# A change to a kernel

A Trainium2 kernel in raw Bass. Each change is traced through the code before it is run; then its result is given, and at the end why.

## The inputs

The reference program's inputs, by name, type and shape:

~~~text
L0_attn_x: float32 [4, 1024, 256]
L0_attn_conv_w: float32 [256, 1, 4]
L0_attn_conv_b: float32 [256]
L0_attn_Win: float32 [256, 80]
L0_attn_b_in: float32 [80]
L0_attn_Wout: float32 [16, 256]
L0_attn_b_out: float32 [256]
L0_attn_A_log: float32 [16]
L0_ffn_gate_w: float32 [8, 256]
L0_ffn_gate_b: float32 [8]
L0_ffn_w1: float32 [8, 256, 1024]
L0_ffn_b1: float32 [8, 1024]
L0_ffn_w2: float32 [8, 1024, 256]
L0_ffn_b2: float32 [8, 256]
L1_attn_a: float32 [64, 64]
L1_attn_b: float32 [64, 64]
L1_attn_c: float32 [64, 64]
L1_ffn_w_gate: float32 [704, 256]
L1_ffn_w_up: float32 [704, 256]
L1_ffn_w_down: float32 [256, 704]
~~~

## The kernel

This version passes the check below. Parts that the changes do not touch are left out, as marked.

~~~python
from contextlib import ExitStack
import concourse.bass as bass
from concourse import mybir
F32 = mybir.dt.float32
I32 = mybir.dt.int32
U32 = mybir.dt.uint32
ALU = mybir.AluOpType
ACT = mybir.ActivationFunctionType
AX_X = mybir.AxisListType.X
P = 128
B, L, D = 4, 1024, 256
TB = L // P
NT = B * TB
KT = D // P
# ... lines 15 to 18 left out
E = 8
H = 1024
HT = H // P
SLOT_TILES = 2 * NT + E - 1
TAB = SLOT_TILES + 2
# ... lines 24 to 34 stand in the diff
FHALF = FI // 2
FT = -(-FI // P)
# ... lines 37 to 40 left out
def build(nc, x, conv_w, conv_b, Win, b_in, Wout, b_out, A_log, gate_w, gate_b, w1, b1, w2, b2,
          ka, kb, kc, w_gate, w_up, w_down, out):
    ctx = ExitStack()
    with ctx:
        def sb(name, shape, dt=F32):
            return ctx.enter_context(nc.sbuf_tensor(name, shape, dt))
        def sem(name):
# ... lines 48 to 61 stand in the diff
        mv = sb("mv", [P, NT, 2])
        ve = sb("ve", [P, NT])
        rstd = sb("rstd", [P, NT])
        stats = sb("stats", [P, 4, 6])
        neghalf = sb("neghalf", [P, 4])
        kseq = sb("kseq", [NK, P + KSEQ])
        kprod = sb("kprod", [NK, LAG, KD])
        a_lag = sb("a_lag", [NK, LAG, KD + 1])
        b1T = sb("b1T", [P, E * HT])
        table_id = sb("table_id", [P, TAB], I32)
        table_gate = sb("table_gate", [P, TAB])
        tile_expert = sb("tile_expert", [1, TAB], I32)
        gather_ids = [sb(f"gather_ids{s}", [P, 1], I32) for s in range(2)]
        scatter_ids = [sb(f"scatter_ids{s}", [P, 1], I32) for s in range(2)]
        def carve(region, at, *shape):
            n = 1
            for s in shape:
                n *= s
            v = region[:, at[0]:at[0] + n]
            at[0] += n
            if len(shape) > 1:
                names = "abcdef"[:len(shape)]
                v = v.rearrange("p (" + " ".join(names) + ") -> p " + " ".join(names),
                                **dict(zip(names, shape)))
            return v
        at = [0]
# ... lines 88 to 94 left out
        at = [0]
# ... lines 96 to 99 left out
        at = [0]
        s_na, s_e, s_l, s_dA, s_Ab, s_Q, s_t1, s_t2 = [carve(W2, at, NT, NS) for _ in range(8)]
        at = [0]
        scanA = carve(R, at, L)
# ... lines 104 to 118 left out
        gwr = carve(R, at, D)
        gwT = carve(R, at, KT, E)
# ... lines 121 to 126 stand in the diff
        ksum = carve(R, at, 8)
        kones = carve(R, at, P)
        kanorm = carve(R, at, KD)
        kmask = carve(R, at, 1)
        zero_rows = carve(R, at, D)
# ... lines 132 to 138 stand in the diff
        r_s = carve(R, at, 2, NT)
        r_hi = carve(R, at, 2, NT)
        r_lo = carve(R, at, 2, NT)
        r_gate = carve(R, at, 2, NT)
        r_first = carve(R, at, E)
        r_tok = carve(R, at, NT)
        r_reset = carve(R, at, E, NT)
        r_ones = carve(R, at, P)
        r_e = carve(R, at, 4, E)
# ... lines 148 to 159 stand in the diff
        hq = [carve(W1, at, FI) for _ in range(2)]
        hqT = carve(W1, at, FT, P)
        hq_w, hq_m = [[carve(W1, at, FI) for _ in range(2)] for _ in range(2)]
        qx_w, qx_m = [[carve(W1, at, D) for _ in range(2)] for _ in range(2)]
        hq_scale = [carve(W1, at, FI // FB) for _ in range(2)]
        qx_scale = [carve(W1, at, D // FB) for _ in range(2)]
        hq_inv, qx_inv = carve(W1, at, FI // FB), carve(W1, at, D // FB)
        mv3, mv4 = [[carve(W1, at, 2) for _ in range(2)] for _ in range(2)]
        ve3, ve4 = [[carve(W1, at, 1) for _ in range(2)] for _ in range(2)]
        rs3, rs4 = [[carve(W1, at, 1) for _ in range(2)] for _ in range(2)]
        nb3, nb4 = [[carve(W1, at, 1) for _ in range(2)] for _ in range(2)]
        st3, st4 = carve(W1, at, 6), carve(W1, at, 6)
        assert at[0] <= E * KT * H
        at = [0]
        wgu = [carve(W2, at, FT, D) for _ in range(2)]
        wdn = carve(W2, at, KT, FI)
# ... lines 176 to 183 stand in the diff
        def s(name):
            if name not in S:
                S[name] = sem(name)
            return S[name]
# ... lines 188 to 190 left out
        DVE_CREDITS = ("y_biased", "conv_read0", "conv_read1", "k_step")
        @block.sync
# ... lines 193 to 211 stand in the diff
            sp.dma_start(b1r[0:E * HT, :], b1.rearrange("e (q p) -> (e q) p", p=P)).then_inc(s("late_in"), 16)
            sp.wait_ge(s("wo_zero"), 1)
            for b in range(B):
# ... lines 215 to 220 left out
            for e in range(E):
                sp.dma_start(W1[:, e * KT * H:(e + 1) * KT * H].rearrange("p (k n) -> p k n", k=KT),
                             w1[e].rearrange("(k p) n -> p k n", p=P)).then_inc(s("w1_in"), 16)
            sp.wait_ge(s("abc_ready"), 3)
            for e in range(E):
                sp.dma_start(W2[:, e * HT * D:(e + 1) * HT * D].rearrange("p (k n) -> p k n", k=HT),
                             w2[e].rearrange("(k p) n -> p k n", p=P)).then_inc(s("w2_in"), 16)
            for g in range(NT // 4):
                sp.wait_ge(s("x1_ready"), g + 1)
                sp.dma_start(x1_tiles[:, 4 * g:4 * g + 4, :], X[:, 4 * g:4 * g + 4, :]).then_inc(s("x1_stored"), 16)
                sp.dma_start(x2_tiles[:, 4 * g:4 * g + 4, :], X[:, 4 * g:4 * g + 4, :]).then_inc(s("x1_stored"), 16)
# ... lines 232 to 239 stand in the diff
                             ).then_inc(s("wq_in"), 16)
                sp.dma_start(wgu[m][0:FLAST, FT - 1, :], w[(FT - 1) * P:FI, :]).then_inc(s("wq_in"), 16)
            sp.dma_start(wdn, w_down.rearrange("(r p) n -> p r n", p=P)).then_inc(s("wq_in"), 16)
            sp.wait_ge(s("scattered0"), 16 * (SLOT_TILES // 2 + 1))
# ... lines 244 to 253 stand in the diff
                    sp.dma_start(strip[m].unsqueeze(1),
                                 strips[bass.ds(h0 + TRING + m, 1)].rearrange("h p n -> p h n")).then_inc(s(f"strip_in{m}"), 16)
            with sp.Fori(0, NT) as i:
                sp.wait_ge(s("rows_done"), i + 1)
                sp.dma_start(out_tiles[:, bass.ds(i, 1), :], X[:, bass.ds(i, 1), :]).then_inc(s("stored"), 16)
            sp.wait_ge(s("stored"), 16 * NT)
        @block.gpsimd
        def _(pool):
            pool.sem_inc(s("y_free"), 2)
            nc.gpsimd.memset(ident[:, :], 0.0).then_inc(s("pool_step"), 1)
            nc.gpsimd.memset(before, 1.0).then_inc(s("pool_step"), 1)
            nc.gpsimd.memset(xT[:, :, :, 0:1], 0.0).then_inc(s("padded"), 1)
            nc.gpsimd.memset(xT[:, :, :, L + 1:L + 4], 0.0).then_inc(s("padded"), 1)
            nc.gpsimd.memset(xc[:, :, :, L - 1:L], 0.0).then_inc(s("padded"), 1)
            pool.wait_ge(s("pool_step"), 2)
            nc.gpsimd.affine_select(out=ident[:, :], in_=ident[:, :], compare_op=ALU.not_equal, fill=1.0, base=0,
                                    pattern=[[-1, P]], channel_multiplier=1).then_inc(s("pool_consts"), 1)
            nc.gpsimd.affine_select(out=before, in_=before, compare_op=ALU.is_gt, fill=0.0, base=0,
                                    pattern=[[1, P]], channel_multiplier=-1).then_inc(s("pool_consts"), 1)
            nc.gpsimd.iota(iota[:, :], pattern=[[1, P]], base=0, channel_multiplier=0,
# ... lines 274 to 282 left out
            nc.gpsimd.memset(kseq[:, 0:P], 0.0).then_inc(s("pool_consts"), 1)
# ... lines 284 to 299 left out
            def gather(t, k, own):
                nc.gpsimd.tensor_copy(gather_ids[k][:, :], table_id[:, bass.ds(t, 1)]).then_inc(s("gather_copied"), 1)
                pool.wait_ge(s("gather_copied"), own)
                pool.sem_inc(s("pool_passed"), 1)
                pool.indirect_dma_start(out=xg[k], out_offset=None, in_=x1_rows,
                                        in_offset=bass.IndirectOffsetOnAxis(ap=gather_ids[k][:, :].bitcast(U32), axis=0)
                                        ).then_inc(s(f"gathered{k}"), 16)
            def scatter(t, k):
                pool.wait_ge(s("y_ready"), t + 1)
                nc.gpsimd.tensor_copy(scatter_ids[k][:, :], table_id[:, bass.ds(t, 1)]).then_inc(s("scatter_copied"), 1)
                pool.wait_ge(s("scatter_copied"), t + 1)
                pool.sem_inc(s("pool_passed"), 1)
# ... lines 312 to 317 stand in the diff
                gather(k, k, k + 1)
            pool.wait_ge(s("xg_used"), 1)
            gather(2, 0, 3)
            with pool.Fori(0, SLOT_TILES - 2, 2) as t2:
                for k in range(2):
# ... lines 323 to 327 left out
                    pool.sem_inc(s("y_free"), 1)
            scatter(SLOT_TILES - 1, 0)
            pool.wait_ge(s("gathered0"), 16 * (SLOT_TILES // 2 + 2))
            pool.wait_ge(s("scattered0"), 16 * (SLOT_TILES // 2 + 1))
            nc.gpsimd.memset(flip, 0.0).then_inc(s("pool_step"), 1)
# ... lines 333 to 339 left out
            steps = {"n": 0, "base": 0}
            POOL_LINKS = 4
            def link(ins):
                steps["n"] += 1
                ins.then_inc(s("pool_link"), 1)
                pool.wait_ge(s("pool_link"), steps["base"] + steps["n"])
            def root(i, k, var, used, ve_, mv_, rs_, nb_, done):
# ... lines 347 to 350 left out
                pool.sem_inc(s("pool_passed"), 1)
                nc.gpsimd.tensor_scalar(nb_[k], rs_[k], mv_[k][:, 0:1], -1.0, ALU.mult, ALU.mult).then_inc(s(done), 1)
            def root3(i, k):
                root(i, k, "ln3_var", "ln3_applied", ve3, mv3, rs3, nb3, "ln3_root")
            def root4(i, k):
                root(i, k, "ln4_var", "rows_done", ve4, mv4, rs4, nb4, "ln4_root")
# ... lines 357 to 361 left out
            def round_x(i, k):
                pool.wait_ge(s("qx_summed"), i + 1)
                if not isinstance(i, int) or i > 1:
                    pool.wait_ge(s("qx_transposed"), i - 1)
                rounded(qx[k], qx_w[k], qx_m[k], qx_scale[k], D).then_inc(s("qx_ready"), 1)
# ... lines 367 to 386 stand in the diff
                for k in range(2):
                    tile(i2 + k, k)
            assert steps["n"] - before_loop == 2 * POOL_LINKS
# ... lines 390 to 395 stand in the diff
            for name in ACT_CREDITS:
                act.sem_inc(s(name), 1)
# ... lines 398 to 400 left out
            for b in range(B):
# ... lines 402 to 404 left out
                for jj in range(TB // 2):
                    act.wait_ge(s("x_transposed"), b * (TB // 2) + jj + 1)
                    nc.scalar.copy(xT[:, m, :, 1 + 256 * jj:257 + 256 * jj],
                                   bank(jj % 2).rearrange("p (k n) -> p k n", k=KT)).then_inc(s("xT_ready"), 1)
                act.wait_ge(s("xT_ready"), (b + 1) * (TB // 2))
                if b >= 2:
                    act.wait_ge(s("proj_done"), b - 1)
                for k in range(KT):
                    nc.scalar.activation(xc[:, m, k, 0:L - 1], xT[:, m, k, 0:L - 1], ACT.Identity, bias=cb[:, k:k + 1],
# ... lines 414 to 418 left out
            act.wait_ge(s("dA_ready"), 1)
            nc.scalar.activation(s_Ab, s_dA, ACT.Exp).then_inc(s("Abar_ready"), 1)
# ... lines 421 to 432 stand in the diff
                return act.value_load(tile_expert[0:1, bass.ds(t, 1)], min_val=0, max_val=E - 1)
            def relu(t):
                e = expert(t)
                act.wait_ge(s("y_done"), t + 1)
                for hb in range(2):
                    act.wait_ge(s("h_transposed"), 2 * t + hb + 1)
                    for q in range(4 * hb, 4 * hb + 4):
                        last = nc.scalar.activation(hT[:, q, :], bank(4 + hb)[:, P * (q % 4):P * (q % 4 + 1)], ACT.Relu,
                                                    bias=b1T[:, bass.ds(e * HT + q, 1)])
                    last.then_inc(s("hT_ready"), 1)
            def x_cols(t, k):
                act.wait_ge(s("xg_used"), t + 1)
                if not isinstance(t, int) or t > 1:
                    act.wait_ge(s("h_done"), 2 * t - 2)
                nc.scalar.copy(xgT[k].rearrange("p k n -> p (k n)"), bank(0)[:, 0:D]).then_inc(s("xgT_ready"), 1)
            def scale(t, k):
                act.wait_ge(s("y_biased"), t + 2)
                nc.scalar.activation(y_out[k], y_out[k], ACT.Copy,
                                     scale=table_gate[:, bass.ds(t, 1)]).then_inc(s("y_ready"), 1)
# ... lines 452 to 472 left out
            for k in range(KT):
# ... lines 474 to 477 left out
                nc.scalar.copy(wdnT[0:FLAST, FT - 1, k * P:(k + 1) * P], src[0:FLAST, FT - 1, :]).then_inc(s("wqT_ready"), 1)
            def x_evac(i, k):
                act.wait_ge(s("qx_transposed"), i + 1)
                nc.scalar.copy(qxT[k].rearrange("p k n -> p (k n)"), bank(7)[:, D:2 * D]).then_inc(s("qxT_ready"), 1)
# ... lines 482 to 487 left out
            def h_evac(i):
                act.wait_ge(s("hq_transposed"), 2 * i + 1)
                act.wait_ge(s("down_done"), i + 1)
                nc.scalar.copy(hqT[:, 0:4, :].rearrange("p k n -> p (k n)"), bank(6)).then_inc(s("hqT_ready"), 1)
                act.wait_ge(s("hq_transposed"), 2 * i + 2)
                nc.scalar.copy(hqT[:, 4, :], bank(7)[:, 0:P])
                nc.scalar.copy(hqT[0:FLAST, FT - 1, :], bank(7)[0:FLAST, P:2 * P]).then_inc(s("hqT_ready"), 1)
            def rows(i):
                return Xf[:, bass.ds(i * D, D)] if not isinstance(i, int) else Xf[:, i * D:(i + 1) * D]
            def in_apply(i, k):
                act.wait_ge(s("ln3_root"), i + 1)
                nc.scalar.activation(rows(i), rows(i), ACT.Identity, bias=nb3[k], scale=rs3[k]).then_inc(s("ln3_applied"), 1)
            def out_apply(i, k):
# ... lines 501 to 524 stand in the diff
        def _(pe):
            for name in PE_CREDITS:
                pe.sem_inc(s(name), 1)
            pe.sem_inc(s("hot_used"), 4)
            pe.wait_ge(s("pool_consts"), 7)
            pe.wait_ge(s("ksum_ready"), 1)
            nc.tensor.matmul(bank(6)[0:NK, 0:1], kones[0:NK, 0:NK], ksum[0:NK, 3:4], start=True, stop=True).then_inc(s("kmean_done"), 1)
# ... lines 532 to 538 stand in the diff
                    for k in range(KT):
                        for j in range(2):
                            last = nc.tensor.transpose(bank(jj % 2)[:, 256 * k + P * j:256 * k + P * j + P],
                                                       X[:, b * TB + 2 * jj + j, k * P:(k + 1) * P], ident[:, :])
                    last.then_inc(s("x_transposed"), 1)
            def project(b):
# ... lines 545 to 549 left out
                for j in range(TB):
# ... lines 551 to 567 left out
            pe.wait_ge(s("proj_read"), B)
# ... lines 569 to 575 left out
            pe.wait_ge(s("wo_in"), 16 * 2 * B)
            def out_rows(g):
                if g >= 2:
                    pe.wait_ge(s("y1_read"), g - 1)
                for i in range(4 * g, 4 * g + 4):
                    b, j = i // TB, i % TB
                    last = nc.tensor.matmul(psum[g % 2][:, (i % 4) // 2, 256 * (i % 2):256 * (i % 2) + 256],
                                            scanC[32 * b:32 * b + NS + 1, P * j:P * (j + 1)],
                                            woR[32 * b:32 * b + NS + 1, :], start=True, stop=True)
                last.then_inc(s("y1_done"), 1)
            def gate_rows(g):
                pe.wait_ge(s("x1_ready"), g + 1)
                if g:
                    pe.wait_ge(s("x1T_ready"), g)
                for i in range(4):
                    for k in range(KT):
                        last = nc.tensor.transpose(psum[2][:, i // 2, 256 * (i % 2) + P * k:256 * (i % 2) + P * k + P],
                                                   X[:, 4 * g + i, P * k:P * (k + 1)], ident[:, :])
# ... lines 594 to 620 stand in the diff
            def x_rows(t, k, m):
                pe.wait_ge(s(f"gathered{k}"), m * 16)
                for kt in range(KT):
                    last = nc.tensor.transpose(bank(0)[:, P * kt:P * kt + P], xg[k][:, P * kt:P * kt + P], ident[:, :])
                last.then_inc(s("xg_used"), 1)
            def h_cols(t):
                for hb in range(2):
                    pe.wait_ge(s("h_ready"), 2 * t + hb + 1)
                    pe.wait_ge(s("hT_ready"), 2 * t + 1)
                    for q in range(4):
                        last = nc.tensor.transpose(bank(4 + hb)[:, P * q:P * q + P],
                                                   h_raw[:, (4 * hb + q) * P:(4 * hb + q + 1) * P], ident[:, :])
# ... lines 633 to 682 left out
            with pe.Fori(0, NK // TRING) as it:
                for half in range(TRING // KG):
                    pe.wait_ge(s(f"conv_read{half}"), it + 1)
                    o = bank(half).rearrange("p (b j c) -> p b j c", b=B, j=TB)
                    for q in range(KG):
                        m = KG * half + q
                        pe.wait_ge(s(f"strip_in{m}"), it * 16 + 16)
# ... lines 690 to 695 left out
            for m in range(2):
                for k in range(KT):
# ... lines 698 to 701 left out
                    for r in range(FT):
                        w = P if r < FT - 1 else FLAST
                        last = nc.tensor.transpose(psum[1 + n % 3].rearrange("p a n -> p (a n)")[:, P * r:P * r + w],
                                                   wgu[m][0:w, r, k * P:(k + 1) * P], ident[0:w, 0:w])
                    last.then_inc(s("wq_transposed"), 1)
                    n += 1
            for k in range(KT):
                pe.wait_ge(s("wqT_ready"), n - 2)
                for r in range(FT):
                    w = P if r < FT - 1 else FLAST
                    last = nc.tensor.transpose(psum[1 + n % 3].rearrange("p a n -> p (a n)")[0:w, P * r:P * r + P],
                                               wdn[:, k, P * r:P * r + w], ident[:, :])
                last.then_inc(s("wq_transposed"), 1)
# ... lines 715 to 720 stand in the diff
            def gate_up(i, k):
                pe.wait_ge(s("qxT_ready"), i + 1)
                later = not isinstance(i, int) or i > 0
                if later:
                    pe.wait_ge(s("silu_ready"), i)
                for m, done in enumerate(("gate_done", "up_done")):
                    if m == 1 and later:
                        pe.wait_ge(s("h_mul"), i)
                    for half in range(2):
                        for kt in range(KT):
                            last = nc.tensor.matmul(psum[m][:, half, 0:FHALF], qxT[k][:, kt, :],
                                                    wguT[m][:, kt, FHALF * half:FHALF * half + FHALF],
                                                    start=(kt == 0), stop=(kt == KT - 1))
                    last.then_inc(s(done), 1)
            def hq_cols(i, k):
                pe.wait_ge(s("hq_ready"), i + 1)
                for r in range(FT):
                    w = P if r < FT - 1 else FLAST
                    last = nc.tensor.transpose(psum[3].rearrange("p a n -> p (a n)")[0:w, P * r:P * r + P],
                                               hq[k][:, P * r:P * r + w], ident[:, :])
                    if r in (3, FT - 1):
                        last.then_inc(s("hq_transposed"), 1)
            def rows(i):
                return Xf[:, bass.ds(i * D, D)] if not isinstance(i, int) else Xf[:, i * D:(i + 1) * D]
            def down_q(i, k):
                for r in range(FT):
                    if r == 0:
                        pe.wait_ge(s("hqT_ready"), 2 * i + 1)
                        if not isinstance(i, int) or i > 1:
                            pe.wait_ge(s("rows_done"), i - 1)
                    elif r == 4:
                        pe.wait_ge(s("hqT_ready"), 2 * i + 2)
                    w = P if r < FT - 1 else FLAST
# ... lines 754 to 777 stand in the diff
                dve.sem_inc(s(name), 1)
            chain, scope = [0], {"sem": "dve_step", "base": 0}
            def link(ins):
                chain[0] += 1
                ins.then_inc(s(scope["sem"]), 1)
                dve.wait_ge(s(scope["sem"]), scope["base"] + chain[0])
            dve.wait_ge(s("consts_in"), 16 * 8)
            V = nc.vector
            link(V.tensor_reduce(ksum[0:NK, 0:1], kar[0:NK, :], AX_X, ALU.add, apply_absolute_value=True))
            V.tensor_copy(ksum[0:NK, 3:4], ksum[0:NK, 0:1]).then_inc(s("ksum_ready"), 1)
            for k in range(KT):
                V.tensor_copy(w48b[:, k, 0:NS], winr[:, k, 0:NS])
                pair = winr[:, k, NS:].rearrange("p (n e) -> p n e", e=2)
                V.tensor_tensor(w48b[:, k, NS:], pair[:, :, 0], pair[:, :, 1], ALU.add)
# ... lines 792 to 826 left out
            def proj_out(b):
                dve.wait_ge(s("proj_done"), b + 1)
                V.tensor_tensor(proj[:, b * TB:(b + 1) * TB, :], bank(4 + b % 2)[:, 0:TB * PROJ].rearrange("p (j n) -> p j n", n=PROJ),
                                bin48.unsqueeze(1).broadcast_to([P, TB, PROJ]), ALU.add).then_inc(s("proj_read"), 1)
# ... lines 831 to 840 left out
            dve.wait_ge(s("proj_read"), B)
# ... lines 842 to 869 left out
            V.tensor_copy(gwT.rearrange("p k n -> p (k n)"), bank(6)[:, 0:KT * E]).then_inc(s("gwT_ready"), 1)
            def ln_var(g, done):
# ... lines 872 to 877 left out
                V.tensor_scalar(ve[:, 4 * g:4 * g + 4], mv[:, 4 * g:4 * g + 4, 1], LN_EPS, None, ALU.add).then_inc(s(done), 1)
# ... lines 879 to 898 left out
            dve.wait_ge(s("logits_done"), NT // 4)
# ... lines 900 to 917 left out
            V.tensor_tensor(r_M, r_oh1, r_oh2, ALU.add).then_inc(s("picked"), 1)
# ... lines 919 to 922 left out
            link(V.tensor_tensor_scan(r_exc, r_reset.rearrange("p e t -> p (e t)"), tot, 0.0, ALU.mult, ALU.add))
            link(V.tensor_scalar(r_e[:, 0, :], et(r_exc)[:, :, NT - 1], 1.0 / P, (P - 1.0) / P - (P - 1.0) / (2 * P), ALU.mult, ALU.add))
            V.tensor_tensor(r_exc, r_exc, tot, ALU.subtract)
            link(V.tensor_scalar(r_e[:, 0, :], r_e[:, 0, :], RINT, RINT, ALU.add, ALU.subtract))
            link(V.tensor_tensor_scan(r_e[:, 1, :], r_ones[:, 0:E], r_e[:, 0, :], 0.0, ALU.mult, ALU.add))
            link(V.tensor_tensor(r_e[:, 2, :], r_e[:, 1, :], r_e[:, 0, :], ALU.subtract))
            link(V.tensor_scalar(r_e[:, 2, :], r_e[:, 2, :], float(P), None, ALU.mult))
            link(V.tensor_tensor(et(r_exc), et(r_exc), r_e[:, 2, :].unsqueeze(2).broadcast_to([P, E, NT]), ALU.add))
            link(V.tensor_tensor(te(r_slot), te(bank(0)[:, 0:NT * E]), et(r_exc).rearrange("p e t -> p t e"), ALU.add))
            for c, hot in enumerate((r_oh1, r_oh2)):
                link(V.tensor_tensor(r_t, hot, r_slot, ALU.mult))
# ... lines 934 to 940 stand in the diff
                                            in1=r_tx[:, 1 - e % 2, :], op0=ALU.is_ge, op1=ALU.add))
            V.tensor_copy(tile_expert[:, :], r_tx[0:1, (E - 2) % 2, :])
            link(V.memset(bank(2)[:, 0:2 * TAB], 0.0))
            with dve.Fori(0, NT - 1, 2) as i2:
# ... lines 945 to 951 stand in the diff
                                    r_gate[:, c, bass.ds(i, 1)], ALU.is_equal, ALU.mult).then_inc(s("hot_ready"), 1)
            dve.wait_ge(s("hot_used"), 2 * NT + 4)
# ... lines 954 to 956 left out
            link(V.tensor_scalar(r_tf[:, 1, :], r_tf[:, 0, :], 0.0, r_dummy, ALU.is_equal, ALU.mult))
            link(V.scalar_tensor_tensor(out=r_tf[:, 0, :], in0=r_tf[:, 0, :], scalar=-1.0, in1=r_tf[:, 1, :], op0=ALU.add, op1=ALU.add))
            V.tensor_copy(table_id[:, :], r_tf[:, 0, :]).then_inc(s("table_ready"), 1)
            def k_steps(t, lo):
                dve.wait_ge(s("k_step"), t * (STEPS // LAG) + (lo // LAG + 1))
                for u in range(LAG):
                    last = V.scalar_tensor_tensor(out=kprod[:, u, :], in0=kseq[:, bass.ds(t * STEPS + (P + lo), KD)], scalar=1.0,
                                                  in1=a_lag[:, u, 1:], op0=ALU.mult, op1=ALU.mult,
                                                  accum_out=kseq[:, bass.ds(t * STEPS + (P + KD + lo + u), 1)])
                last.then_inc(s("k_step"), 1)
# ... lines 967 to 970 left out
            def y_bias(t, k, e):
                dve.wait_ge(s("y_done"), t + 2)
                dve.wait_ge(s("y_free"), t + 1)
                V.tensor_tensor(y_out[k], bank(6)[:, 0:D], B2[:, bass.ds(e * D, D)], ALU.add).then_inc(s("y_biased"), 1)
# ... lines 975 to 1029 left out
            for k in range(2):
                dve.wait_ge(s(f"conv_read{k}"), NK // KG // 2 + 1)
            scope["sem"], chain[0] = "tile_step", 0
            STEPS_Q = 16
            def rows(i):
                return Xf[:, bass.ds(i * D, D)] if not isinstance(i, int) else Xf[:, i * D:(i + 1) * D]
            def passed():
                dve.sem_inc(s("dve_passed"), 1)
            def step(ins):
                chain[0] += 1
                ins.then_inc(s(scope["sem"]), 1)
                return chain[0]
            def after(n):
                dve.wait_ge(s(scope["sem"]), scope["base"] + n)
            def variance(src, st, mv_, ve_, k, done):
# ... lines 1045 to 1048 left out
                V.tensor_scalar(ve_[k], mv_[k][:, 1:2], LN_EPS, None, ALU.add).then_inc(s(done), 1)
            def blocks_step(j, n, src, w_, m_, scale, inv, w, done):
# ... lines 1051 to 1068 left out
                V.tensor_tensor(w_, w_, m_, ALU.add).then_inc(s(done), 1)
            def in_var(i, k):
                if not isinstance(i, int) or i > 1:
                    dve.wait_ge(s("ln3_root"), i - 1)
                variance(rows(i), st3, mv3, ve3, k, "ln3_var")
            def x_blocks(i, k):
                dve.wait_ge(s("ln3_applied"), i + 1)
                if not isinstance(i, int) or i > 1:
                    dve.wait_ge(s("qx_ready"), i - 1)
                return rows(i), qx_w[k], qx_m[k], qx_scale[k], qx_inv, D, "qx_summed"
            def h_blocks(i, k):
                if not isinstance(i, int) or i > 1:
                    dve.wait_ge(s("hq_ready"), i - 1)
                return hq[k], hq_w[k], hq_m[k], hq_scale[k], hq_inv, FI, "hq_summed"
            def h_product(i, k):
                dve.wait_ge(s("silu_ready"), i + 1)
                dve.wait_ge(s("up_done"), i + 1)
                if not isinstance(i, int) or i > 1:
                    dve.wait_ge(s("hq_transposed"), 2 * i - 2)
                halves = lambda v: v.rearrange("p (a n) -> p a n", a=2)
                V.tensor_tensor(halves(hq[k]), halves(silu), psum[1][:, :, 0:FHALF], ALU.mult).then_inc(s("h_mul"), 1)
# ... lines 1090 to 1116 stand in the diff
                for k in range(2):
                    tile(i2 + k, k)
            assert chain[0] - before_loop == 2 * STEPS_Q, chain[0] - before_loop
# ... lines 1120 to 1125 stand in the diff
        'L0_ffn_w2', 'L0_ffn_b2', 'L1_attn_a', 'L1_attn_b', 'L1_attn_c', 'L1_ffn_w_gate', 'L1_ffn_w_up',
        'L1_ffn_w_down']
_OUTS = [((B, L, D), 'float32')]
def kernel(**inputs):
# ... lines 1130 to 1134 left out
    for name in _INS:
        a = np.ascontiguousarray(inputs[name])
        arrays[f"in_{name}"] = a
        args.append(nc.dram_tensor(f"in_{name}", a.shape, mybir.dt.from_np(a.dtype), kind="ExternalInput").ap())
    for i, (shape, dtype) in enumerate(_OUTS):
        args.append(nc.dram_tensor(f"out_{i}", shape, mybir.dt.from_np(np.dtype(dtype)), kind="ExternalOutput").ap())
# ... lines 1141 to 1143 left out
~~~

## The check

Each version is built for the chip and then run in the instruction-level simulator with its race detector on. The run must end, and the outputs must be finite and agree with the reference within bounds. A version can fail by a data race, a semaphore race, a deadlock, NaN or inf, wrong values, a read of memory that it has not written, or a refusal by the build. The simulator fills memory that was never written with NaN and refuses most reads of bytes that still belong to an earlier tile.

## Change 1, to the kernel above

~~~diff
--- before.py
+++ after.py
@@ -24,11 +24,13 @@
 DUMMY = NT * P
 NK, KD = 64, 64
 CH = D // NK
-STEPS = 14
-LAG = 7
+STEPS = 16
+LAG = 8
 KSEQ = KD + STEPS * (SLOT_TILES - 1)
 assert KSEQ >= L
 TRING = 8
+K_TILES = (L - KD) // STEPS
+R_SIZE = 8320
 KG = 4
 FI = 704
 FB = 16
@@ -48,14 +50,14 @@
             return ctx.enter_context(nc.semaphore(name))
         x1_rows = nc.dram_tensor("x1_rows", [DUMMY + P, D], F32, kind="Internal").ap()
         x2_rows = nc.dram_tensor("x2_rows", [DUMMY + P, D], F32, kind="Internal").ap()
-        k_rows = nc.dram_tensor("k_rows", [NK, P + KSEQ], F32, kind="Internal").ap()
+        k_rows = nc.dram_tensor("k_rows", [NK, P + L], F32, kind="Internal").ap()
         x_tiles = x.rearrange("b (j p) d -> p (b j) d", p=P)
         out_tiles = out.rearrange("b (j p) d -> p (b j) d", p=P)
         x1_tiles = x1_rows[0:DUMMY, :].rearrange("(i p) d -> p i d", p=P)
         x2_tiles = x2_rows[0:DUMMY, :].rearrange("(i p) d -> p i d", p=P)
         W1 = sb("W1", [P, E * KT * H])
         W2 = sb("W2", [P, E * HT * D])
-        R = sb("R", [P, 9392])
+        R = sb("R", [P, R_SIZE])
         X = sb("X", [P, NT, D])
         ident = sb("ident", [P, P])
         iota = sb("iota", [P, P])
@@ -121,6 +123,7 @@
         gbr = carve(R, at, E)
         b1r = carve(R, at, P)
         x1T = carve(R, at, 4, KT, P)
+        lgT = [scanA[:, 0:4 * P], scanA[:, 4 * P:]]
         krow = carve(R, at, KD + KD)
         kbr = carve(R, at, KD)
         kar = carve(R, at, KD)
@@ -132,7 +135,7 @@
         before = carve(R, at, P)
         shared = at[0]
         ABC = carve(R, at, 3, TB, B, 2 * NS)
-        assert at[0] <= 9392
+        assert at[0] <= R_SIZE
         at = [shared]
         r_p, r_t, r_oh1, r_oh2, r_p2, r_M, r_exc, r_slot = [carve(R, at, NT * E) for _ in range(8)]
         r_red = carve(R, at, 4, NT)
@@ -148,12 +151,12 @@
         r_dummy = carve(R, at, 1)
         r_tf = carve(R, at, 2, TAB)
         r_tx = carve(R, at, 2, TAB)
-        hot_lo = [carve(R, at, P) for _ in range(4)]
-        assert at[0] <= 9392, at[0]
+        assert at[0] <= R_SIZE, at[0]
         at = [0]
         hot_hi = [carve(R, at, 2, TAB) for _ in range(4)]
-        strip = [W1[:, m * L:(m + 1) * L] for m in range(TRING)]
-        at = [TRING * L]
+        hot_lo = [carve(R, at, P) for _ in range(4)]
+        strip = [R[:, m * L:(m + 1) * L] for m in range(TRING)]
+        at = [NT * D]
         qx = [carve(W1, at, D) for _ in range(2)]
         qxT = [carve(W1, at, KT, P) for _ in range(2)]
         silu = carve(W1, at, FI)
@@ -176,8 +179,8 @@
         wguT = [carve(W2, at, KT, FI) for _ in range(2)]
         wdnT = carve(W2, at, FT, D)
         psum = [ctx.enter_context(nc.psum_tensor(f"bank{k}", [P, 2, 512], F32)) for k in range(4)]
-        Xr = R[:, 0:NT * D]
-        flip = R[:, NT * D:NT * D + P]
+        Xr = W1[:, 0:NT * D]
+        flip = W2[:, E * HT * D - P:]
         def bank(k):
             return psum[k // 2][:, k % 2, :]
         S = {}
@@ -193,19 +196,15 @@
         def _(sp):
             sp.dma_start(cw, conv_w.rearrange("(k p) o t -> p k (o t)", p=P)).then_inc(s("consts_in"), 16)
             sp.dma_start(cb, conv_b.rearrange("(k p) -> p k", p=P), allow_slow_non_contiguous=True).then_inc(s("consts_in"), 16)
-            for h in range(2):
-                sp.dma_start(X[:, 4 * h:4 * h + 4, :], x_tiles[:, 4 * h:4 * h + 4, :]).then_inc(s(f"x_in{h}"), 16)
+            sp.dma_start(X[:, 0:4, :], x_tiles[:, 0:4, :]).then_inc(s("x_in0"), 16)
             for k in range(KT):
                 sp.dma_start(winr[:, k, :], Win[k * P:(k + 1) * P, :]).then_inc(s("consts_in"), 16)
             sp.dma_start(binr, b_in.rearrange("(a n) -> a n", a=1).broadcast_to([P, 5 * NS])).then_inc(s("consts_in"), 16)
             sp.dma_start(alog, A_log.rearrange("(a n) -> a n", a=1).broadcast_to([P, NS])).then_inc(s("consts_in"), 16)
             sp.dma_start(kar[0:NK, :], ka).then_inc(s("consts_in"), 16)
             sp.dma_start(krow[0:NK, 0:KD], kc).then_inc(s("consts_in"), 16)
-            with sp.Fori(1, B) as b:
-                for h in range(2):
-                    sp.wait_ge(s(f"x_in{h}"), 16 * b)
-                    sp.dma_start(X[:, bass.ds(b * TB + 4 * h, 4), :], x_tiles[:, bass.ds(b * TB + 4 * h, 4), :]
-                                 ).then_inc(s(f"x_in{h}"), 16)
+            for g in range(1, NT // 4):
+                sp.dma_start(X[:, 4 * g:4 * g + 4, :], x_tiles[:, 4 * g:4 * g + 4, :]).then_inc(s(f"x_in{g}"), 16)
             sp.dma_start(kbr[0:NK, :], kb).then_inc(s("late_in"), 16)
             sp.dma_start(gbr, gate_b.rearrange("(a n) -> a n", a=1).broadcast_to([P, E])).then_inc(s("late_in"), 16)
             sp.dma_start(gwr[0:E, :], gate_w).then_inc(s("late_in"), 16)
@@ -232,8 +231,12 @@
             sp.wait_ge(s("x1_stored"), 16 * (2 + 2 * (NT // 4)))
             sp.wait_ge(s("x1_transposed"), NT // 4)
             sp.dma_start(B2, b2.rearrange("(a e) n -> a (e n)", a=1).broadcast_to([P, E * D])).then_inc(s("b2_in"), 16)
-            sp.wait_ge(s("k_step"), STEPS // LAG * (SLOT_TILES - 1) + 1)
-            sp.dma_start(k_rows, kseq[:, :]).then_inc(s("k_stored"), 16)
+            sp.wait_ge(s("k_step"), STEPS // LAG * K_TILES + 1)
+            sp.dma_start(k_rows, kseq[:, 0:P + L]).then_inc(s("k_stored"), 16)
+            sp.wait_ge(s("k_stored"), 16)
+            strips = bass.AP(tensor=k_rows.tensor, offset=1, ap=[[P + L, NK], [1, P], [1, L]])
+            for m in range(TRING):
+                sp.dma_start(strip[m], strips[m]).then_inc(s(f"strip_in{m}"), 16)
             sp.wait_ge(s("y_done"), SLOT_TILES + 1)
             for m, w in enumerate((w_gate, w_up)):
                 sp.dma_start(wgu[m][:, 0:FT - 1, :], w[0:(FT - 1) * P, :].rearrange("(r p) n -> p r n", p=P)
@@ -244,10 +247,6 @@
             sp.wait_ge(s("scattered1"), 16 * (SLOT_TILES // 2))
             for g in range(NT // 4):
                 sp.dma_start(X[:, 4 * g:4 * g + 4, :], x2_tiles[:, 4 * g:4 * g + 4, :]).then_inc(s(f"x2_in{g}"), 16)
-            sp.wait_ge(s("k_stored"), 16)
-            strips = bass.AP(tensor=k_rows.tensor, offset=1, ap=[[P + KSEQ, NK], [1, P], [1, L]])
-            for m in range(TRING):
-                sp.dma_start(strip[m], strips[m]).then_inc(s(f"strip_in{m}"), 16)
             with sp.Fori(0, NK - 2 * TRING + 1, TRING) as h0:
                 for m in range(TRING):
                     sp.wait_ge(s("strip_used"), h0 + m + 1)
@@ -312,6 +311,13 @@
                 pool.indirect_dma_start(out=x2_rows, in_=y_out[k], in_offset=None, compute_op=ALU.add,
                                         out_offset=bass.IndirectOffsetOnAxis(ap=scatter_ids[k][:, :].bitcast(U32), axis=0)
                                         ).then_inc(s(f"scattered{k}"), 16)
+            pool.wait_ge(s("places_ready"), 1)
+            with pool.Fori(0, NT - 1, 2) as i2:
+                for m in range(4):
+                    pool.wait_ge(s("hot_used"), 2 * i2 + (m + 1))
+                    pool.sem_inc(s("pool_passed"), 1)
+                    nc.gpsimd.tensor_scalar(hot_lo[m], iota[:, :], r_lo[:, m % 2, bass.ds(i2 + m // 2, 1)], None,
+                                            ALU.is_equal).then_inc(s("hot_lo_ready"), 1)
             pool.wait_ge(s("table_ready"), 1)
             pool.wait_ge(s("x1_stored"), 16 * (2 + 2 * (NT // 4)))
             for k in range(2):
@@ -367,20 +373,20 @@
             def round_h(i, k):
                 pool.wait_ge(s("hq_summed"), i + 1)
                 rounded(hq[k], hq_w[k], hq_m[k], hq_scale[k], FI).then_inc(s("hq_ready"), 1)
-            def tile(i, k, ahead=3, behind=True):
+            def tile(i, k, ahead=4, behind=True):
+                if ahead > 3:
+                    root3(i + 4, k)
+                round_h(i, k)
                 if ahead > 2:
-                    root3(i + 3, 1 - k)
-                round_h(i, k)
-                if ahead > 1:
-                    round_x(i + 2, k)
+                    round_x(i + 3, 1 - k)
                 if behind:
-                    root4(i - 1, 1 - k)
+                    root4(i - 2, k)
+            for i in range(4):
+                root3(i, i % 2)
             for i in range(3):
-                root3(i, i % 2)
-            for i in range(2):
-                round_x(i, i)
+                round_x(i, i % 2)
             tile(0, 0, behind=False)
-            tile(1, 1)
+            tile(1, 1, behind=False)
             before_loop = steps["n"]
             with pool.Fori(2, NT - 5, 2) as i2:
                 steps["base"] = (i2 - 2) * POOL_LINKS
@@ -390,6 +396,7 @@
             steps["base"] = (NT - 4 - 2 - 2) * POOL_LINKS
             for i in range(NT - 4, NT):
                 tile(i, i % 2, ahead=NT - 1 - i)
+            root4(NT - 2, 0)
             root4(NT - 1, 1)
         @block.scalar
         def _(act):
@@ -421,12 +428,20 @@
             for k in range(2):
                 act.wait_ge(s("abc_transposed"), k + 1)
                 nc.scalar.copy(scanA[:, 512 * k:512 * k + 512], bank(k)).then_inc(s("scanA_ready"), 1)
+            def logits_out(g):
+                act.wait_ge(s("logits_turned"), g + 1)
+                if g >= 2:
+                    act.wait_ge(s("logits_done"), g - 1)
+                nc.scalar.copy(lgT[g % 2][0:E, :], bank(7)[0:E, :]).then_inc(s("lgT_ready"), 1)
             for g in range(NT // 4):
                 act.wait_ge(s("x1_transposed"), g + 1)
                 if g:
-                    act.wait_ge(s("logits_done"), g)
+                    act.wait_ge(s("logits_turned"), g)
                 nc.scalar.copy(x1T.rearrange("p i k n -> p (i k n)"),
                                psum[2][:, :, :].rearrange("p a n -> p (a n)")).then_inc(s("x1T_ready"), 1)
+                if g:
+                    logits_out(g - 1)
+            logits_out(NT // 4 - 1)
             act.wait_ge(s("centered"), 1)
             nc.scalar.activation(r_t, r_p, ACT.Exp).then_inc(s("route_exp"), 1)
             def expert(t):
@@ -501,24 +516,29 @@
                 act.wait_ge(s("ln4_root"), i + 1)
                 nc.scalar.activation(rows(i), bank(4 + k)[:, 0:D], ACT.Identity, bias=nb4[k], scale=rs4[k]
                                      ).then_inc(s("rows_done"), 1)
-            def tile(i, k, ahead=3, behind=True):
+            def tile(i, k, ahead=4, behind=2):
+                if behind > 0:
+                    h_evac(i - 1)
+                if ahead > 1:
+                    x_evac(i + 2, k)
                 if ahead > 0:
-                    x_evac(i + 1, 1 - k)
                     gate_silu(i + 1)
-                if ahead > 2:
-                    in_apply(i + 3, 1 - k)
-                h_evac(i)
-                if behind:
-                    out_apply(i - 1, 1 - k)
-            for i in range(3):
+                if ahead > 3:
+                    in_apply(i + 4, k)
+                if behind > 1:
+                    out_apply(i - 2, k)
+            for i in range(4):
                 in_apply(i, i % 2)
-            x_evac(0, 0)
+                if i == 1:
+                    x_evac(0, 0)
             gate_silu(0)
-            tile(0, 0, behind=False)
-            with act.Fori(1, NT - 4, 2) as i1:
+            x_evac(1, 1)
+            for i in range(2):
+                tile(i, i, behind=i)
+            with act.Fori(2, NT - 5, 2) as i2:
                 for k in range(2):
-                    tile(i1 + k, 1 - k)
-            for i in range(NT - 3, NT):
+                    tile(i2 + k, k)
+            for i in range(NT - 4, NT + 1):
                 tile(i, i % 2, ahead=NT - 1 - i)
             out_apply(NT - 1, 1)
         @block.tensor
@@ -532,7 +552,7 @@
             def x_turned(b):
                 for jj in range(TB // 2):
                     if jj % 2 == 0:
-                        pe.wait_ge(s(f"x_in{jj // 2}"), 16 * (b + 1))
+                        pe.wait_ge(s(f"x_in{(b * TB + 2 * jj) // 4}"), 16)
                     n = b * (TB // 2) + jj
                     if n >= 2:
                         pe.wait_ge(s("xT_ready"), n - 1)
@@ -594,27 +614,34 @@
                 last.then_inc(s("x1_transposed"), 1)
             def logits(g):
                 pe.wait_ge(s("x1T_ready"), g + 1)
+                if g:
+                    pe.wait_ge(s("lgT_ready"), g)
+                for k in range(KT):
+                    last = nc.tensor.matmul(bank(7)[0:E, :].rearrange("p (i n) -> p i n", i=4), gwT[:, k, :],
+                                            x1T[:, :, k, :], start=(k == 0), stop=(k == KT - 1))
+                last.then_inc(s("logits_turned"), 1)
+            def logits_back(g):
+                pe.wait_ge(s("lgT_ready"), g + 1)
                 for i in range(4):
-                    for k in range(KT):
-                        last = nc.tensor.matmul(bank(6)[:, E * (4 * g + i):E * (4 * g + i + 1)], x1T[:, i, k, :],
-                                                gwT[:, k, :], start=(k == 0), stop=(k == KT - 1))
+                    last = nc.tensor.transpose(bank(6)[:, E * (4 * g + i):E * (4 * g + i + 1)],
+                                               lgT[g % 2][0:E, P * i:P * (i + 1)], ident[0:E, 0:E])
                 last.then_inc(s("logits_done"), 1)
             pe.wait_ge(s("gwT_ready"), 1)
-            for g in range(NT // 4):
-                out_rows(g)
-                if g >= 2:
+            for g in range(NT // 4 + 4):
+                if g < NT // 4:
+                    out_rows(g)
+                if 2 <= g < NT // 4 + 2:
                     gate_rows(g - 2)
-                if g >= 3:
+                if 3 <= g < NT // 4 + 3:
                     logits(g - 3)
-            for g in range(NT // 4, NT // 4 + 3):
-                if g - 2 < NT // 4:
-                    gate_rows(g - 2)
-                logits(g - 3)
+                if g >= 4:
+                    logits_back(g - 4)
             pe.wait_ge(s("picked"), 1)
             nc.tensor.matmul(bank(0)[:, 0:NT * E], before, r_M, start=True, stop=True).then_inc(s("ranks_done"), 1)
             nc.tensor.matmul(bank(1)[:, 0:NT * E], r_ones, r_M, start=True, stop=True).then_inc(s("ranks_done"), 1)
             with pe.Fori(0, NT - 1, 2) as i2:
                 for c in range(4):
+                    pe.wait_ge(s("hot_lo_ready"), 2 * i2 + (c + 1))
                     pe.wait_ge(s("hot_ready"), 2 * i2 + (c + 1))
                     nc.tensor.matmul(bank(2)[:, 0:2 * TAB], hot_lo[c], hot_hi[c].rearrange("p a n -> p (a n)"),
                                      start=False, stop=False, skip_group_check=True).then_inc(s("hot_used"), 1)
@@ -715,6 +742,8 @@
                 n += 1
             def qx_cols(i, k):
                 pe.wait_ge(s("qx_ready"), i + 1)
+                if not isinstance(i, int) or i:
+                    pe.wait_ge(s("qxT_ready"), i)
                 for kt in range(KT):
                     last = nc.tensor.transpose(bank(7)[:, D + P * kt:D + P * kt + P], qx[k][:, P * kt:P * kt + P], ident[:, :])
                 last.then_inc(s("qx_transposed"), 1)
@@ -754,24 +783,26 @@
                     nc.tensor.matmul(bank(4 + k)[:, 0:D], hqT[0:w, r, :], wdnT[0:w, r, :], start=(r == 0), stop=False)
                 nc.tensor.matmul(bank(4 + k)[:, 0:D], ident[:, :], rows(i), start=False, stop=True
                                  ).then_inc(s("down_done"), 1)
+            def tile(i, k, ahead=2, behind=True):
+                if behind:
+                    hq_cols(i - 1, 1 - k)
+                if ahead > 1:
+                    qx_cols(i + 2, k)
+                if ahead > 0:
+                    gate_up(i + 1, 1 - k)
+                if behind:
+                    down_q(i - 1, 1 - k)
             pe.wait_ge(s("wqT_ready"), n)
             qx_cols(0, 0)
             gate_up(0, 0)
-            def tile(i, k):
-                qx_cols(i + 1, 1 - k)
-                gate_up(i + 1, 1 - k)
-                hq_cols(i, k)
-                down_q(i, k)
-            tile(0, 0)
+            qx_cols(1, 1)
+            tile(0, 0, behind=False)
             tile(1, 1)
             with pe.Fori(2, NT - 3, 2) as i2:
                 for k in range(2):
                     tile(i2 + k, k)
-            qx_cols(NT - 1, 1)
-            gate_up(NT - 1, 1)
-            for k in range(2):
-                hq_cols(NT - 2 + k, k)
-                down_q(NT - 2 + k, k)
+            for i in range(NT - 2, NT + 1):
+                tile(i, i % 2, ahead=NT - 1 - i)
         @block.vector
         def _(dve):
             for name in DVE_CREDITS:
@@ -934,7 +965,8 @@
                 link(V.tensor_reduce(r_s[:, c, :], te(r_t), AX_X, ALU.add))
             link(V.tensor_scalar(r_hi, r_s, 1.0 / P, -(P - 1.0) / (2 * P), ALU.mult, ALU.add))
             link(V.tensor_scalar(r_hi, r_hi, RINT, RINT, ALU.add, ALU.subtract))
-            link(V.scalar_tensor_tensor(out=r_lo, in0=r_hi, scalar=-float(P), in1=r_s, op0=ALU.mult, op1=ALU.add))
+            V.scalar_tensor_tensor(out=r_lo, in0=r_hi, scalar=-float(P), in1=r_s, op0=ALU.mult, op1=ALU.add
+                                   ).then_inc(s("places_ready"), 1)
             link(V.tensor_scalar(r_tx[:, 0, :], iota[:, 0:TAB], r_e[:, 1, 0:1], None, ALU.is_ge))
             for e in range(1, E - 1):
                 link(V.scalar_tensor_tensor(out=r_tx[:, e % 2, :], in0=iota[:, 0:TAB], scalar=r_e[:, 1, e:e + 1],
@@ -945,7 +977,6 @@
                 for m in range(4):
                     i, c = i2 + m // 2, m % 2
                     dve.wait_ge(s("hot_used"), 2 * i2 + (m + 1))
-                    V.tensor_scalar(hot_lo[m], iota[:, :], r_lo[:, c, bass.ds(i, 1)], None, ALU.is_equal)
                     V.tensor_scalar(hot_hi[m][:, 0, :], iota[:, 0:TAB], r_hi[:, c, bass.ds(i, 1)],
                                     r_tok[:, bass.ds(i, 1)], ALU.is_equal, ALU.mult)
                     V.tensor_scalar(hot_hi[m][:, 1, :], iota[:, 0:TAB], r_hi[:, c, bass.ds(i, 1)],
@@ -1090,27 +1121,27 @@
             def out_var(i, k):
                 dve.wait_ge(s("down_done"), i + 2)
                 variance(bank(4 + k)[:, 0:D], st4, mv4, ve4, k, "ln4_var")
-            def tile(i, k, ahead=3, behind=True):
+            def tile(i, k, ahead=4, behind=True):
                 h_product(i, k)
-                if ahead > 2:
-                    in_var(i + 3, 1 - k)
+                if ahead > 3:
+                    in_var(i + 4, k)
                 dve.wait_ge(s("h_mul"), i + 1)
-                h, x = h_blocks(i, k), x_blocks(i + 2, k) if ahead > 1 else None
+                h, x = h_blocks(i, k), x_blocks(i + 3, 1 - k) if ahead > 2 else None
                 nh = nx = 0
                 for j in range(7):
                     nh = blocks_step(j, nh, *h)
                     if x:
                         nx = blocks_step(j, nx, *x)
                 if behind:
-                    out_var(i - 1, 1 - k)
+                    out_var(i - 2, k)
+            for i in range(4):
+                in_var(i, i % 2)
             for i in range(3):
-                in_var(i, i % 2)
-            for i in range(2):
-                n, x = 0, x_blocks(i, i)
+                n, x = 0, x_blocks(i, i % 2)
                 for j in range(7):
                     n = blocks_step(j, n, *x)
             tile(0, 0, behind=False)
-            tile(1, 1)
+            tile(1, 1, behind=False)
             before_loop = chain[0]
             with dve.Fori(2, NT - 5, 2) as i2:
                 scope["base"] = (i2 - 2) * STEPS_Q
@@ -1120,6 +1151,7 @@
             scope["base"] = (NT - 4 - 2 - 2) * STEPS_Q
             for i in range(NT - 4, NT):
                 tile(i, i % 2, ahead=NT - 1 - i)
+            out_var(NT - 2, 0)
             out_var(NT - 1, 1)
 _INS = ['L0_attn_x', 'L0_attn_conv_w', 'L0_attn_conv_b', 'L0_attn_Win', 'L0_attn_b_in', 'L0_attn_Wout',
         'L0_attn_b_out', 'L0_attn_A_log', 'L0_ffn_gate_w', 'L0_ffn_gate_b', 'L0_ffn_w1', 'L0_ffn_b1',
~~~

### Trace

1. Hunks in order.
- Constants: `STEPS` 16, `LAG` 8, `K_TILES` = 960/16 = 60, `R_SIZE` 8320; `KSEQ` = 64+16·70 = 1184.
- `k_rows` is [64, 1152]; `R` shrinks from 9392.
- `lgT` aliases the two halves of `scanA` = `R[:, 0:1024]`.
- `hot_lo` moves behind `hot_hi` at the start of `R`; `strip` moves to `R[:, 0:8192]`; the W1 carve starts at 8192.
- `Xr` moves to W1, `flip` to the last 128 columns of W2.
- SP: one `x_in{g}` per group; `k_rows` stored after `k_step` 121; the first strips load right after `k_stored`.
- Pool: `hot_lo` loop (`places_ready`, `hot_used`, `hot_lo_ready`); final pipeline one tile deeper.
- ACT: `logits_out` (bank 7 to `lgT`); final tile reordered.
- PE: `x_in` index; `logits` into bank 7, `logits_back` into bank 6; `hot_lo_ready` wait; `qxT_ready` wait in `qx_cols`; tile reordered.
- DVE: `places_ready`; `hot_lo` write removed; pipeline deeper.

2. Space. SBUF: `R` loses 4288 B per partition; `kseq` gains 560 B, `kprod` 256 B, `a_lag` 260 B, a net shrink. W1 had `TRING * L` = 8192 as its start and now has `NT * D` = 8192. W2 carve: 3072+1408+2816+1536 = 8832, below `flip` at 16256. In `R`, `hot_hi` ends at 4·2·73 = 584 and `hot_lo` at 1096. The carve sizes behind the `R_SIZE` assert are left out.

3. Input loads. b=1, jj=2 waits on `x_in3` for tiles 12..15, and b=3, jj=2 on `x_in7`. Each semaphore has one DMA, so 16 means landed.

4. Logits. Does `lgT` overwrite live `scanA`, or a neighbour? It stays inside `scanA`; `out_rows` reads `scanC`, a separate name whose carve is left out along with the scan code. Bank 7: `logits(g)` waits `lgT_ready >= g`, the copy `logits_out(g-1)`. `lgT[g%2]` is rewritten after `logits_done >= g-1`, the read by `logits_back(g-2)`. Cycle check at PE trip g=4: `gate_rows(2)` needs `x1T_ready` 2, which ACT gives before `logits_out(0)`; `logits(1)` needs `lgT_ready` 1, which needs `logits_turned` 1 from trip 3. `logits_out(2)` needs `logits_done` 1 from trip 4. `logits_done` ends at 8, matching DVE's wait. The output is 8 × 512 fp32, one bank.

5. `hot_lo` on Pool. `r_lo` is covered by `places_ready`. At i2=0, m=0, `hot_used >= 1` is met by the credit of 4; at i2=2, m=0, `>= 5` is the first matmul, the reader of `hot_lo[0]`. The last is i2=30, m=3: 64. PE waits `hot_lo_ready` up to 64, the total. Operands are SBUF, legal for GpSimd. The dropped `link` leaves no DVE reader of `r_lo`. Of the earlier users of `R[:, 584:1096]`, the `lgT` readers precede `logits_done` 8, which DVE waits on before `places_ready`.

6. Early strips. `k_step` reaches 121 after 120 groups of 8, filling `kseq` to column 128+64+960 = 1152, the range stored. Later `k_steps` write from column 1152 up and only read below it. The strip pattern ends at 1+63·1152+127+1023 = 73727, the last element of 73728. Do strips over `R[:, 0:8192]` hit live expert buffers while slot tiles 60..70 run? The places of `xg`, `hT`, `y_out`, `h_raw` and `B2` are left out. The routing tables and `b1T` are separate tensors. The fill of `Xr` is left out too.

7. Final pipeline, liveness. Credits come from the passing waits: `down_done` carries 1 (`out_var` waits i+2). Prologue: `in_var(2)` needs `ln3_root` 1; `root3(2)` needs `in_apply(0)`; ACT's `x_evac(0)` after `in_apply(1)` needs `round_x(0)`, which follows `root3(3)`, needing only `in_apply(1)` and `in_var(3)`. `round_x(2)` needs `qx_transposed` 1, and `x_blocks(2)` needs `in_apply(2)` and `qx_ready` 1. All of these arrive.
Steady state: PE `tile(i)`'s `down_q(i-1)` needs `rows_done >= i-2`, `out_apply(i-3)` in ACT tile i-1, which needs DVE `out_var(i-3)` in tile i-1. DVE `in_var(i+4)` needs `root3(i+2)` from Pool tile i-2. `x_blocks(i+3)` needs `in_apply(i+3)` from ACT tile i-1. `root4(i-2)` needs the rows of i-4. No wait points forward. Link counts per tile stay constant for tiles 2..27. The tails give `out_var`, `root4` and `out_apply` for 30 and 31; ACT `tile(32)` does `h_evac(31)` and `out_apply(30)`.

8. `qxT[k]` reuse. `x_evac(i+2)` overwrites what `gate_up(i)` read. It waits `qx_transposed >= i+3`, from `qx_cols(i+2)` in PE tile i, after `gate_up(i)` in tile i-1. The Trainium skill, "TensorE: Matmul & The Clock Gate", states that matmuls complete in program order, which closes it.

9. Bank 7 in the final stage. Its users are `hq_cols` (psum[3] columns 512..767, which are bank 7 columns 0..255, r=4 and 5), `qx_cols` (`bank(7)[:, D + P * kt:...]`, columns 256..511), `x_evac` reading 256..511, and `h_evac` reading `bank(7)[:, 0:P]` and `[0:FLAST, P:2 * P]`.
In the passing order, `qx_cols(i+1)` came after `down_q(i-1)`, which waits `hqT_ready >= 2i`, the end of `h_evac(i-1)`. `gate_up` with its `qxT_ready` wait then stood between `qx_cols` and `hq_cols`. Every PE write to bank 7 was thus apart from ACT's reads.
New order, tile 1: `hq_cols(0)` takes `hq_transposed` to 2, then `qx_cols(3)` runs at once. Its waits are `qx_ready >= 4` (Pool `round_x(3)` in tile 0) and `qxT_ready >= 3` (`x_evac(2)`, ACT tile 0). ACT tile 1 opens with `h_evac(0)`, which reads bank 7 after `hq_transposed >= 2`. Does either new wait imply `hqT_ready >= 2`? `x_evac(2)` precedes `h_evac(0)` on ACT. `round_x(3)` depends on `qx_cols(1)` and on DVE tile 0, which needs `in_apply(3)` and `gate_silu(0)`, all earlier. `hqT_ready >= 2` is first waited on in `down_q(0)`, after `qx_cols(3)`. In the other direction `h_evac(0)` waits on no `qx_transposed`. So the PE write to bank 7 and the ACT read of bank 7 are unordered, and both are released by the same `hq_cols` transposes, on all four quadrants. The same holds for tiles 2 to 29. The Trainium skill, "PSUM — Partial Sum Buffer", states that two engines on one bank × quadrant collide even on disjoint columns.

10. The other bank 6 and 7 pairs. `hq_cols(i-1)` against `x_evac(i+1)`: `gate_up(i)` in tile i-1 waits `qxT_ready >= i+1`, which covers `x_evac(i)` only. `hq_ready >= i` goes back to `h_product(i-1)` and `in_apply(i+2)` in ACT tile i-2, after `x_evac(i)`. `x_evac(i+1)` in ACT tile i-1 is covered for i ≤ 29 only if Pool's `root3(i+3)` implies it; that needs `in_apply(i+1)`, from tile i-3. It is not covered, so this is a second unordered pair on bank 7. `hq_cols(i-1)` against `h_evac(i-2)` is closed by `down_q(i-2)`.

11. Weighing. Counts, loop bounds and liveness close. The buffer aliasing under the early strips rests on unprinted lines and is not counted. The printed lines show unordered TensorE writes and ScalarE reads on bank 7 on every steady tile. The bytes are disjoint, so values in the simulator could still be right; the fault is the bank conflict. The forecast is a data race, first at `hq_cols(0)` against `x_evac(2)` or at `qx_cols(3)` against `h_evac(0)`.

Verdict before the run: it fails with a data race (chance of passing: 42 in 100).

### Result

The version failed with a data race.

~~~text
PsumBankConflict: PSUM bank conflict (core 0): PE WRITE(bank3) and the earlier Activation READ(bank3) both use PSUM bank 7, partitions 0-31, and nothing orders them: the earlier instruction is Activation instruction #782 and engine PE is only synchronized with Activation instructions through #781.
Prior Instruction I-1131 : ACT TensorCopy wait:S[qx_transposed]>=3 out=[dt.float32@W1_set+8704:[[16384, 128], [1, 256]]] in=[dt.float32@bank3_set+768:[[1024, 128], [1, 256]]]  update:S[qxT_ready]++1
Current Instruction I-2370 :  PE Matmult out=[dt.float32@bank3_set+512:[[1024, 128], [1, 128]]] in=[dt.float32@ident_set:[[128, 128], [1, 128]], dt.float32@W1_set+10432:[[16384, 128], [1, 128]]] start_tensor_calc=True stop_tensor_calc=True is_transpose=True tile_size=(128, 128) tile_position=(0, 0) 
~~~

## Trying a fix

Step 10 found this pair: Activation I-1131, waiting `qx_transposed` 3, is `x_evac(2)`; PE I-2370, reading W1 at 10432, is `hq_cols(0)` at r=4. PE needs `qxT_ready >= i + 2` before `hq_cols(i - 1)`. Step 9's pair also needs `hqT_ready >= 2 * i` before `qx_cols(i + 2)`.

~~~diff
--- before.py
+++ after.py
@@ -786,6 +786,10 @@
             def tile(i, k, ahead=2, behind=True):
                 if behind:
+                    if ahead > 0:
+                        pe.wait_ge(s("qxT_ready"), i + 2)
                     hq_cols(i - 1, 1 - k)
                 if ahead > 1:
+                    if behind:
+                        pe.wait_ge(s("hqT_ready"), 2 * i)
                     qx_cols(i + 2, k)
                 if ahead > 0:
~~~

Both bank 7 directions now have a completed ACT read before the PE write. `x_evac(i + 1)` belongs to ACT tile i-1, and `h_evac(i - 1)` needs only the preceding `hq_cols` and `down_q(i - 2)`, so neither wait points forward. Tile 30 asks for 32, the final `qxT_ready` count; tiles 31 and 32 add no wait. The remaining risk is a hidden fault in left-out final-stage lines or later rows, but printed buffer reuse closes, so passing is likely. Chance of passing: 85 in 100.

The patched version stopped with an error in the simulator.

~~~text
ValueError: sem-ge-reg wait on semaphore #143 (rows_done) compares with register Pool_tmp_608 = -1, which the hardware reads as unsigned 4294967295. A wait value must be between 0 and 2147483647.
~~~

### A second try, on top of the first

The first fault is gone where it struck: Pool reaches this wait only after `round_x(5)` has waited for `qx_transposed >= 4`, so `hq_cols(0)` and `qx_cols(3)` have run. A hidden fault now shows. The message names `rows_done`, `Pool_tmp_608`, -1. Pool's loop starts at i2 = 2, and the change made its call `root4(i - 2, k)`, so `root` gets a register i of 0. `root4` passes `rows_done` as `used`; its left-out wait likely asks for i - 1, skipped only for integers below 2. Before, `root4(i - 1, 1 - k)` gave 0. Tiles 2 and 3 must be peeled with integer indices. Then `(i2 - 4) * POOL_LINKS` starts at zero, and twelve trips with one traced leave eleven times eight, `(NT - 4 - 2 - 4) * POOL_LINKS`. Printed register waits on other engines start at zero or above.

~~~diff
--- before.py
+++ after.py
@@ -388,11 +388,13 @@
             tile(0, 0, behind=False)
             tile(1, 1, behind=False)
+            for i in range(2, 4):
+                tile(i, i % 2)
             before_loop = steps["n"]
-            with pool.Fori(2, NT - 5, 2) as i2:
-                steps["base"] = (i2 - 2) * POOL_LINKS
+            with pool.Fori(4, NT - 5, 2) as i2:
+                steps["base"] = (i2 - 4) * POOL_LINKS
                 for k in range(2):
                     tile(i2 + k, k)
             assert steps["n"] - before_loop == 2 * POOL_LINKS
-            steps["base"] = (NT - 4 - 2 - 2) * POOL_LINKS
+            steps["base"] = (NT - 4 - 2 - 4) * POOL_LINKS
             for i in range(NT - 4, NT):
                 tile(i, i % 2, ahead=NT - 1 - i)
~~~

The first register-indexed `root4` now receives 2, so its likely wait value is 1. Integer calls for rows 0 and 1 skip it, as `root3` already does. The Pool order of tiles is unchanged, and the link total continues through the peel, loop and tail. The risk is a wrong link base or a later fault in left-out `root` or `gate_silu` waits; the arithmetic matches the passing scheme, so a pass is expected. Chance of passing: 86 in 100.

The patched version passed the check.

The run confirms that no data race is reported and the values agree; it was not run on a chip. The patch cures the bank conflict with real orderings; neither wait was tested alone. The `qxT_ready` wait also holds back r 0 to 3, which write bank 6, giving up that overlap with `x_evac`. Waiting at `r == 4` would do. The second try inferred the wait of `root` from left-out lines; the message's `rows_done` and -1 agree with it, and "must be peeled" is false: a guard could serve.

## Why change 1 failed

The rule is in the Trainium skill, "PSUM — Partial Sum Buffer": two engines on one bank × quadrant collide even on disjoint columns. Before the change, `gate_up(i + 1)` and its `qxT_ready` wait stood between `qx_cols(i + 1)` and `hq_cols(i)`.

The second fault has its own rule: a wait value in a register is compared as unsigned, so it may not be negative on any trip.

On a chip, an overlap in time raises `PSUM_COLLISION` and can give the reader wrong data.

The trace in hindsight. Step 10 decided it: at i=1 it is the reported pair. Step 11 left open which pair comes first; `hq_cols(0)` precedes `qx_cols(3)` on PE. Step 9's pair is real by the printed order, though no run reported it; the patched version closes it.

Step 6, "only read below it", is false: at t=60, lo=8 the read spans columns 1096..1159, past 1152, harmlessly. Step 10, "for i ≤ 29", is false: `root3(i+3)` exists up to i=28 and the pair up to i=30.

Step 7 wrote that `root4(i-2)` "needs the rows of i-4" without trying the first loop trip, i=2, where no such row exists; that trip held the second fault. Step 11, "liveness close", is false for the same reason: the wait value on that trip is -1. Steps 7 and 10 inferred the waits of `root` and the `down_done` credit from left-out lines.

The patched version ran to the end with its values compared. That settles step 2's `R_SIZE` assert, step 6's aliasing and, with the second patch in place, the liveness of step 7 as far as the check can see.

To carry over. When a raw Bass pipeline is reordered and two engines use one PSUM bank, even on disjoint columns, list every write and read of that bank. For each pair on different engines that shares a quadrant, find the wait that orders it, including waits that a moved function used to supply in passing. When the pipeline is also made deeper, work out every wait value on the first trip of each register loop: an index that fell by one can make it negative.
